# A change to a kernel

A Trainium2 kernel in raw Bass. Each change is traced through the code before it is run; then its result is given, and at the end why.

## The inputs

The reference program's inputs, by name, type and shape:

~~~text
x: float32 [3125, 64]
src: int32 [100000]
dst: int32 [100000]
edge_attr_16: float32 [100000, 16]
edge_attr_32: float32 [100000, 32]
edge_type_3: int32 [100000]
node_type_2: int32 [3125]
L0_gnn_W1: float32 [2, 64, 64]
L0_gnn_b1: float32 [2, 64]
L0_gnn_W2: float32 [2, 64, 64]
L0_gnn_b2: float32 [2, 64]
L0_gnn_W3: float32 [2, 64, 64]
L0_gnn_b3: float32 [2, 64]
L0_gnn_W4: float32 [2, 64, 64]
L0_gnn_b4: float32 [2, 64]
L0_gnn_W5: float32 [3, 16, 64]
L0_gnn_b5: float32 [3, 64]
L1_gnn_We: float32 [32, 64]
L1_gnn_be: float32 [64]
L1_gnn_Wm: float32 [64, 64]
L1_gnn_bm: float32 [64]
~~~

## The kernel

This version passes the check below. Parts that the changes do not touch are left out, as marked.

~~~python
import concourse.bass as bass
from concourse import mybir
from contextlib import ExitStack
N_NODES = 3125
N_EDGES = 100000
C = 64
F0, F1 = 16, 32
T_EDGE = 3
P = 128
NP = 125
NT = N_NODES // NP
CH = 512
TILES = CH // P
CHUNKS = 2 * -(-N_EDGES // (4 * CH))
# ... lines 15 to 23 left out
GROUPS = 5
BOUNDS = (0, 6, 12, 18, 23, 25)
BATCH = 4
# ... lines 27 to 35 left out
EACH = CHUNKS // 2
PAIRS = EACH
# ... lines 38 to 41 left out
PE_EDGES = 2 * P
# ... lines 43 to 57 left out
def gnn_program(nc, t, out):
    f32, bf16, f16, i32 = mybir.dt.float32, mybir.dt.bfloat16, mybir.dt.float16, mybir.dt.int32
    ALU, ACT, AX = mybir.AluOpType, mybir.ActivationFunctionType, mybir.AxisListType
    ctx = ExitStack()
    with ctx:
# ... lines 63 to 85 left out
        ident = sb("ident", [P, P])
# ... lines 87 to 98 left out
        wm = sb("wm", [C + 1, C])
        wm_mean = sb("wm_mean", [C + 1, 1])
# ... lines 101 to 106 left out
        x_sb = sb("x_sb", [NP, NT, C])
# ... lines 108 to 137 left out
        cross = sb("cross", [NP, NT])
# ... lines 139 to 159 left out
        feat = [sb(f"feat{s}", [P, CH]) for s in range(2)]
        featm = [sb(f"featm{s}", [P, CH]) for s in range(2)]
# ... lines 162 to 172 left out
        stage0 = [sb(f"stage0_{s}", [P, TILES, 2 * C]) for s in range(2)]
        before, y, down, mexp = h3d, q2_sb, msg, run
# ... lines 175 to 183 left out
        pair_of = stage0[0][:, :, :].rearrange("p j c -> p (j c)")[0:CHUNKS, 0:PE_EDGES]
        whole, rest = (stage0[1][:, :, :].rearrange("p j c -> p (j c)")[0:CHUNKS, q * PE_EDGES:(q + 1) * PE_EDGES] for q in range(2))
# ... lines 186 to 191 left out
        slots, parts = ([zeros[:, :].bitcast(f16)[:, b * PAIR_EDGES:(b + 1) * PAIR_EDGES] for b in at]
                        for at in (range(SLOTS), range(SLOTS, SLOTS + 2)))
# ... lines 194 to 197 left out
        both_parts = typed[0][0:NP, :, :, :].rearrange("p a i c -> p (a i c)").bitcast(bf16)
        table0 = [part.rearrange("p (i c) -> p i c", c=2 * C)
                  for part in (both_parts[:, 0:NT * 2 * C], both_parts[:, NT * 2 * C:2 * NT * 2 * C], ntype_all[:, :].bitcast(bf16)[:, 0:NT * 2 * C])]
        left0 = typed[1][0:NP, :, :, :].rearrange("p a i c -> p (a i c)").rearrange("p (i c) -> p i c", c=2 * C)
        H_by_table = H[:, :, C:3 * C].rearrange("p i (c w) -> p i w c", w=2)
        def by_table(ap):
            return ap.rearrange("p i (w c) -> p i w c", w=2)
        feat1 = feat + featm
        relu = relu + [prod[0][:, :]]
        own = [b[:, :, :].rearrange("p j c -> p (j c)") for b in inj]
        acc, x1 = (typed[0][0:NP, a, :, :] for a in range(2))
        got0_all = typed[1][:, 0, :, :]
        got0, across = got0_all[0:NP, :, :], typed[1][0:NP, 1, :, :]
        x1_centred = across
        sq, centred = H[:, :, 2 * C:3 * C], H[:, :, 3 * C:4 * C]
        cut0 = sb("cut0", [NP, C])
        mean = sb("mean", [NP, NT])
        var = sb("var", [NP, NT])
        std = sb("std", [NP, NT])
        rstd = sb("rstd", [NP, NT])
# ... lines 218 to 224 stand in the diff
        wide = [pb(f"wide{s}", 2 * CH) for s in range(2)]
        bank = [pb(f"bank{b}", CH) for b in range(4)]
        q_sum = [wide[0][:, s * CH:(s + 1) * CH] for s in range(2)]
        p_pick = [wide[1][:, s * CH:(s + 1) * CH] for s in range(2)]
        p_inj, p_num, p_prob, p_out0 = bank
        p_m, p_decay, p_out1 = bank[0:3], bank[3], wide[0]
        p_hot = [wide[1][:, s * CH:(s + 1) * CH] for s in range(2)]
        s_const, s_nodes, s_edges = sem("s_const"), sem("s_nodes"), sem("s_edges")
        s_w24, s_w31 = sem("s_w24"), sem("s_w31")
        s_wzero, s_weights, s_ones = sem("s_wzero"), sem("s_weights"), sem("s_ones")
        s_keys, s_iota, s_zeros = sem("s_keys"), sem("s_iota"), sem("s_zeros")
        s_half, s_signs = sem("s_half"), sem("s_signs")
        s_typed, s_proj, s_sel = sem("s_typed"), sem("s_proj"), sem("s_sel")
        s_h24, s_h3, s_rowlists, s_lists = sem("s_h24"), sem("s_h3"), sem("s_rowlists"), sem("s_lists")
        s_row_i, s_end, s_shift = sem("s_row_i"), sem("s_end"), sem("s_shift")
        s_first_i, s_last_i, s_injzero, s_inj = sem("s_first_i"), sem("s_last_i"), sem("s_injzero"), sem("s_inj")
        s_fix, s_fixed, s_mbcol, s_mbps, s_mb_i = sem("s_fix"), sem("s_fixed"), sem("s_mbcol"), sem("s_mbps"), sem("s_mb_i")
        s_vec, s_fix_row = sem("s_vec"), sem("s_fix_row")
        s_idx = sems("s_idx")
        got_rows = [sem(f"got_rows_{b}") for b in range(RING)]
# ... lines 245 to 251 left out
        run_ready, runT, staged, stored = sems("run_ready"), sems("runT"), sems("staged"), sems("stored")
        s_cut, s_square, s_squared, s_var, s_sqrt, s_x1, s_x1_out = (sem("s_cut"), sem("s_square"), sem("s_squared"),
                                                                      sem("s_var"), sem("s_sqrt"), sem("s_x1"), sem("s_x1_out"))
        s_got = [sem(f"s_got_{g}") for g in range(GROUPS)]
        z_ready, relu_ready = sems("z_ready"), sems("relu_ready")
        first_ready, before_ready, y_ready, own_relu = sems("first_ready"), sems("before_ready"), sems("y_ready"), sems("own_relu")
        updown_ready, decay_ready, expm_ready = sems("updown_ready"), sems("decay_ready"), sems("expm_ready")
        mexp_ready, s_run, n_run, max_out = sems("mexp_ready"), sems("s_run"), sems("n_run"), sems("max_out")
        s_ones1 = sem("s_ones1")
        feat1_in = feat_in + inj_in
        feat1_base = [64 * EACH, 64 * EACH, 16 * EACH, 16 * EACH]
        s_slot_rows, s_slots = sem("s_slot_rows"), sem("s_slots")
        s_rounded, s_left = sem("s_rounded"), sem("s_left")
        slots_in, parts_in = [sem(f"slots_in_{b}") for b in range(SLOTS)], sems("parts_in")
        hot_ready, picked, own_ready = sems("hot_ready"), sems("picked"), sems("own_ready")
        s_mb, s_maxwide, s_maxps, s_dmx, s_wgt = (sem("s_mb"), sem("s_maxwide"),
                                                                  sem("s_maxps"), sem("s_dmx"), sem("s_wgt"))
        s_feats, s_fT, s_fTsb, s_y = sem("s_feats"), sem("s_fT"), sem("s_fTsb"), sem("s_y")
        block = ctx.enter_context(nc.Block())
        def chunk_of(c):
            return (c % 2, c // 2, c) if 0 <= c < CHUNKS else None
        def nodes_at(g):
            return slice(BOUNDS[g], BOUNDS[g + 1])
        def size(g):
            return BOUNDS[g + 1] - BOUNDS[g]
        def group_of(i):
# ... lines 278 to 283 stand in the diff
        def rows_to(c):
            return sum(16 * 2 * tiles_of(k) for k in range(c % RING, c + 1, RING))
        def rows_of_stage0(b):
            return rows_to(max(range(b, CHUNKS, RING)))
        copies0 = [len(range(s, UNITS, 2)) for s in range(2)]
        slots0 = [16 * len(range(b, UNITS, SLOTS)) for b in range(SLOTS)]
        def columns_of(u):
            return min(2, PICKS - 2 * u) * PE_EDGES
        def rows_of_unit(u):
            first, last = PICKED[2 * u:2 * u + 2][0], PICKED[2 * u:2 * u + 2][-1]
            rows = d_pick[first:last + 1:max(last - first, 1), :].rearrange("(o a) e -> o a e", o=1)
            return rows.to_broadcast([P, columns_of(u) // PE_EDGES, PE_EDGES])
        def piece_of(tile):
            return next(p for p, (a, b) in enumerate(PIECES) if a <= tile < b)
        def first_piece(u):
            return piece_of(u * NT)
        def last_piece(u):
            return piece_of(u * NT + NT - 1)
        hot_base = [len(PIECES), 0]
        def slots_of_unit(u):
            return pick_slots[u % SLOTS][:, 0:columns_of(u)].rearrange("p (a e) -> p a e", e=PE_EDGES)
# ... lines 305 to 308 left out
        def _(sp):
# ... lines 310 to 317 left out
            all_idx = t["src"].rearrange("(c p) k -> p c k", p=P)
# ... lines 319 to 322 left out
            of_chunk = t["src"].rearrange("(c p) k -> c p k", p=P)
            for b in range(2):
                sp.dma_start(src_rows[b], of_chunk[:, b * C:(b + 1) * C, :]).then_inc(s_const, 16)
            sp.dma_start(ident[:, :], t["ident"]).then_inc(s_const, 16)
# ... lines 327 to 336 left out
            for dst, src in ((d_keep, keep_r), (d_pen, pen_r), (d_type, type_r)):
                sp.dma_start(dst.rearrange("a (p b) -> (a p) b", p=P), src[:, :]).then_inc(s_lists, 16)
# ... lines 339 to 342 left out
            sp.wait_ge(s_ones, 3)
# ... lines 344 to 357 left out
            sp.dma_start(wm[0:C, :], t["Wm"]).then_inc(s_weights, 16)
            sp.dma_start(wm[C:C + 1, :], t["bm"]).then_inc(s_weights, 16)
# ... lines 360 to 366 left out
            def load_features0(s, r, of_edge):
                wait(sp, masked[s], r)
                for h in range(2):
                    sp.dma_start(types[s][h * C:(h + 1) * C, :],
                                 d_type[:, bass.ds(of_edge[h], CH)].to_broadcast([C, CH])).then_inc(feat_in[s], 16)
                    sp.dma_start(feat[s][h * C:h * C + T_EDGE * F0, :],
# ... lines 373 to 400 left out
            sp.dma_start(x_sb[:, :, :], t["x"].rearrange("(p i) c -> p i c", i=NT)).then_inc(s_fixed, 16)
# ... lines 402 to 437 left out
            sp.wait_ge(s_ones1, 1)
# ... lines 439 to 442 left out
            for g in range(GROUPS):
                sp.wait_ge(s_x1, g + 1)
                for a, b in ((0, WHOLE), (WHOLE, NP)):
                    sp.dma_start(d_x1.rearrange("(p i) c -> p i c", i=NT)[a:b, nodes_at(g), :], x1[a:b, nodes_at(g), :]).then_inc(s_x1_out, 16)
# ... lines 447 to 455 left out
            for s in range(2):
                sp.wait_ge(stored[s], 16 * 2 * EACH)
            sp.dma_start(cut1[:, :, :], d_run1[CUT_ROW:CUT_ROW + 1, :].rearrange("a (q c) -> a q c", q=2).to_broadcast([NP, 2, C])).then_inc(s_cut, 16)
            for g in range(GROUPS):
                sp.wait_ge(s_x1, GROUPS + g + 1)
                sp.dma_start(out.rearrange("(p i) c -> p i c", i=NT)[:, nodes_at(g), :], x1[:, nodes_at(g), :]).then_inc(s_x1_out, 16)
            sp.wait_ge(s_x1_out, 3 * 16 * GROUPS)
        @block.gpsimd
        def _(pool):
            pool.iota(node_i[:, :], pattern=[[1, NT]], base=0, channel_multiplier=NT).then_inc(s_iota, 1)
            pool.iota(lane_i[:, :], pattern=[[0, 1]], base=0, channel_multiplier=HALF).then_inc(s_iota, 1)
            pool.iota(slot_i[:, :], pattern=[[1, KT]], base=0, channel_multiplier=KT).then_inc(s_iota, 1)
            pool.iota(pick_i[:, :], pattern=[[NP, NT]], base=0, channel_multiplier=1).then_inc(s_iota, 1)
# ... lines 469 to 473 left out
            for s in range(2):
                pool.memset(feat[s][:, :], 1.0).then_inc(s_ones, 1)
            pool.memset(ones[:, :], 1.0).then_inc(s_ones, 1)
# ... lines 477 to 480 left out
            def gather0(c):
# ... lines 482 to 487 left out
                for h in range(2):
                    for j in range(tiles_of(c)):
                        at = h * TILES + j
                        pool.indirect_dma_start(out=ring[c % RING][:, j, h, :], out_offset=None, in_=d_h24,
                                                in_offset=bass.IndirectOffsetOnAxis(ap=idx[:, c, at:at + 1], axis=0)).then_inc(got_rows[c % RING], 16)
            def gather1(c):
                if c >= RING1:
                    pool.wait_ge(z_ready[c % 2], (c - RING1) // 2 + 1)
                for h in range(2):
                    for j in range(PE_J):
                        at = h * TILES + j
                        pool.indirect_dma_start(out=rows1[c % RING1][:, j, h, :], out_offset=None, in_=d_x1,
                                                in_offset=bass.IndirectOffsetOnAxis(ap=idx[:, c, at:at + 1], axis=0)).then_inc(got_rows[c % RING1], 16)
            pool.wait_ge(s_h24, 32)
            for c in range(AHEAD):
                gather0(c)
            pool.wait_ge(s_injzero, 16 * ZEROS)
            pool.wait_ge(s_first_i, 1)
            for i in range(NT):
                pool.indirect_dma_start(out=d_inj, out_offset=bass.IndirectOffsetOnAxis(ap=first_i[:, i:i + 1], axis=0),
                                        in_=H_all[:, i, 3 * C:4 * C], in_offset=None).then_inc(s_inj, 16)
            for c in range(AHEAD, CHUNKS):
                gather0(c)
            pool.wait_ge(s_last_i, 1)
            pool.wait_ge(s_lists, 96)
            for s in range(2):
                pool.wait_ge(stored[s], 16 * (CHUNKS // 2))
# ... lines 515 to 520 stand in the diff
            pool.wait_ge(s_mb_i, 1)
            for s in range(2):
                pool.wait_ge(max_out[s], 32 * (CHUNKS // 2))
            for q, of_edge in ((1, d_before), (2, d_own)):
                pool.indirect_dma_start(out=max_ab[:, q:q + 1], out_offset=None, in_=of_edge,
                                        in_offset=bass.IndirectOffsetOnAxis(ap=mb_i[:, 0:1], axis=0)).then_inc(s_mb, 16)
            for s in range(2):
                pool.wait_ge(stored[s], 16 * 2 * EACH)
            pool.indirect_dma_start(out=cross_all, out_offset=None, in_=d_run1,
                                    in_offset=bass.IndirectOffsetOnAxis(ap=cross_i[:, 0:1], axis=0)).then_inc(s_fix, 16)
            for i in range(NT):
                pool.indirect_dma_start(out=H_all[:, i, 0:2 * C], out_offset=None, in_=d_run1,
                                        in_offset=bass.IndirectOffsetOnAxis(ap=last1_i[:, i:i + 1], axis=0)).then_inc(s_got[group_of(i)], 16)
        @block.scalar
        def _(act):
            act.wait_ge(s_half, 1)
            act.wait_ge(s_keys, 16)
            for n, i in enumerate(range(NT_DVE, NT)):
                if n >= 2:
                    act.wait_ge(s_signs, n - 1)
                act.activation(sign[n % 2][:, :], keys[:, :], ACT.Sign, bias=node_half[:, i:i + 1],
# ... lines 542 to 565 left out
            def copy_q2(s, r, c):
                act.wait_ge(q2_ready[s], r + 1)
                wait(act, msg_ready[s], r)
                act.activation(q2_sb[s][:, :], q_sum[s], ACT.Copy).then_inc(q2_copied[s], 1)
# ... lines 570 to 579 left out
            def store0(s, r, c):
                act.wait_ge(runT[s], r + 1)
                wait(act, stored[s], 16 * r)
                act.activation(stage0[s][:, :, :].rearrange("p j c -> p (j c)"), p_out0[:, :], ACT.Copy).then_inc(staged[s], 1)
                act.wait_ge(staged[s], r + 1)
                act.dma_start(d_run0[bass.ds(2 * CH * c, 2 * CH), :].rearrange("(p j h) c -> p j (h c)", j=TILES, h=2),
                              stage0[s][:, :, :]).then_inc(stored[s], 16)
            for u in range(PICK_LEAD):
                copy_picked(u)
            for c in range(CHUNKS - 2):
                for work, d in ((exponents, -1), (copy_keep, 0), (widen, -1), (copy_q2, 0)):
                    if chunk_of(c + d):
                        work(*chunk_of(c + d))
                for u in range(PICK_LEAD, UNITS):
                    if last_piece(u) == AHEAD_PIECES + c + 1:
                        copy_picked(u)
                if chunk_of(c - 2):
                    store0(*chunk_of(c - 2))
            for work, back in ((exponents, 3), (copy_keep, 2), (widen, 3), (copy_q2, 2), (store0, 4), (exponents, 2), (widen, 2),
                               (copy_keep, 1), (copy_q2, 1), (exponents, 1), (store0, 3), (widen, 1), (store0, 2), (store0, 1)):
                work(*chunk_of(CHUNKS - back))
            def square_and_root(g, first):
# ... lines 602 to 608 stand in the diff
                act.activation(sq[:, at, :], src, ACT.Square).then_inc(s_squared, 1)
                act.wait_ge(s_var, first + g + 1)
                act.activation(std[:, at], var[:, at], ACT.Sqrt).then_inc(s_sqrt, 1)
            for g in range(GROUPS):
                square_and_root(g, 0)
            act.wait_ge(s_x1, GROUPS)
            act.activation(table[0][:, 0:NT, :], x1, ACT.Copy).then_inc(s_rounded, 1)
            act.wait_ge(s_left, 3)
            act.activation(table[1][:, 0:NT, :], across, ACT.Copy).then_inc(s_rounded, 1)
            def messages(s, r, c):
                act.wait_ge(z_ready[s], r + 1)
                if c >= 3:
                    act.wait_ge(max_out[1 - s], 32 * ((c - 3) // 2 + 1))
                act.activation(relu[c % 3][C:P, :], p_m[c % 3][C:P, :], ACT.Relu).then_inc(own_relu[s], 1)
                act.wait_ge(own_relu[s], r + 1)
                act.activation(p_m[c % 3][:, :], p_m[c % 3][:, :], ACT.Relu).then_inc(relu_ready[s], 1)
            def decays(s, r, c):
                act.wait_ge(y_ready[s], r + 1)
                act.activation(up[s], y[s][:, :], ACT.Relu).then_inc(updown_ready[s], 1)
                act.activation(down[s][:, :], y[s][:, :], ACT.Relu, scale=-1.0).then_inc(updown_ready[s], 1)
                wait(act, n_run[s], r)
                act.wait_ge(updown_ready[s], 2 * r + 2)
                act.activation(expm[s][:, :], down[s][:, :], ACT.Exp, scale=-1.0).then_inc(expm_ready[s], 1)
            def decay(s, r, c):
                if c > 0:
                    act.wait_ge(n_run[1 - s], r + s)
                act.activation(p_decay[:, :], up[s], ACT.Exp, scale=-1.0).then_inc(decay_ready[s], 1)
            def store_max(s, r, c):
                act.wait_ge(own_relu[s], r + 1)
                for of_edge, values in ((d_before, before[s][C:P, :]), (d_own, relu[c % 3][C:P, :])):
                    act.dma_start(of_edge.rearrange("(c e) a -> c (e a)", c=C)[:, bass.ds(c * CH, CH)],
                                  values).then_inc(max_out[s], 16)
            def store1(s, r, c):
                act.wait_ge(stored[s], 16 * (EACH + r))
                for q in range(2):
                    act.wait_ge(runT[s], EACH + 2 * r + q + 1)
                    act.activation(stage1[s][:, :, :, q, :], p_out1[:, q * CH:(q + 1) * CH].rearrange("p (j h c) -> p j h c", j=TILES, h=2),
                                   ACT.Copy).then_inc(staged[s], 1)
# ... lines 647 to 660 stand in the diff
                if g >= 2:
                    act.wait_ge(s_y, g - 1)
                for _, n, a, b in batches(g):
                    act.wait_ge(s_fT, batches_to[g] + n + 1)
                    act.activation(featsT[g % 2][n][0:C, 0:(b - a) * NP], bank[n][0:C, 0:(b - a) * NP], ACT.Copy).then_inc(s_fTsb, 1)
                square_and_root(g, GROUPS)
        @block.tensor
        def _(pe):
            pe.wait_ge(s_w24, 32)
            for i in range(NT):
                if i * NP in (0, FIRST):
                    pe.wait_ge(s_typed, 4 if i else 2)
                if i >= 4:
                    pe.wait_ge(s_sel, i - 3)
                for k in range(2):
                    ins = pe.matmul(bank[i % 4][0:NP, 0:2 * C], x_typed[k][:, i * NP:(i + 1) * NP], w_nodes[:, k, C:3 * C],
                                    start=(k == 0), stop=(k == 1))
                ins.then_inc(s_proj, 1)
            pe.wait_ge(s_w31, 64)
            for i in range(NT):
# ... lines 681 to 688 left out
            pe.matmul(wide[0][0:NP, 0:1], shift, end[:, NT - 1:NT], start=True, stop=True).then_inc(s_shift, 1)
            pe.wait_ge(s_ones, 3)
# ... lines 691 to 697 left out
            def add_rows(s, c, which):
                rows = [ring[c % RING][:, j, :, :].rearrange("p h c -> p (h c)") for j in range(TILES)]
                for j in range(tiles_of(c)):
                    ins = pe.matmul(q_sum[s][:, j:CH:TILES], rows[j][:, which:4 * C:2], ident[:, :], is_transpose=True,
                                    start=False, stop=True, skip_group_check=True)
                if c in PICKED:
                    n = PICKED.index(c)
                    at = n % 2 * PE_EDGES + which * P
                    ins = pe.matmul(q_sum[s][:, PE_J:CH:TILES], ident[:, :], picked_sb[n // 2 % PICK_RING][:, at:at + P],
# ... lines 707 to 720 left out
            def project0(s, r, c):
                pe.wait_ge(masked[s], r + 1)
                wait(pe, q2_copied[s], r)
                pe.matmul(q_sum[s], w5[:, :], featm[s][:, :], start=True, stop=True)
# ... lines 725 to 729 left out
            def turn_inj(s, r, c):
# ... lines 731 to 733 left out
                for j in range(TILES):
                    ins = pe.matmul(p_inj[:, j:CH:TILES], inj[s][:, j, :], ident[:, :], is_transpose=True,
# ... lines 736 to 740 left out
            def numerator(s, r, c):
# ... lines 742 to 744 left out
                for j in range(TILES):
                    ins = pe.matmul(p_num[:, j * P:(j + 1) * P], prod[s][:, j:CH:TILES], ident[:, :], is_transpose=True,
                                    start=True, stop=True)
                ins.then_inc(num_ready[s], 1)
            def turn_prob(s, r, c):
# ... lines 750 to 752 left out
                for j in range(TILES):
                    ins = pe.matmul(p_prob[:, j:CH:TILES], prob_wide[s][:, j, :, :].rearrange("p h c -> p (h c)"), ident[:, :],
                                    is_transpose=True, start=True, stop=True)
                ins.then_inc(probT[s], 1)
            def turn_run(s, r, c):
                pe.wait_ge(run_ready[s], r + 1)
                if c > 0:
                    pe.wait_ge(staged[1 - s], r + s)
                for j in range(TILES):
                    ins = pe.matmul(p_out0[:, j * P:(j + 1) * P], run[s][:, j:CH:TILES], ident[:, :], is_transpose=True,
# ... lines 763 to 767 left out
            for c in range(-1, CHUNKS - 2):
                if AHEAD_PIECES + c + 1 < len(PIECES):
                    pick0(AHEAD_PIECES + c + 1)
                for work, d in ((project0, 1), (turn_inj, 1), (numerator, 0), (difference, 0), (turn_prob, -1), (turn_run, -2)):
                    if chunk_of(c + d):
                        work(*chunk_of(c + d))
            for work, back in ((numerator, 2), (difference, 2), (turn_prob, 3), (turn_run, 4), (turn_inj, 1), (project0, 1),
                               (turn_prob, 2), (numerator, 1), (difference, 1), (turn_run, 3), (turn_run, 2), (turn_prob, 1), (turn_run, 1)):
                work(*chunk_of(CHUNKS - back))
            def project1(s, r, c):
# ... lines 778 to 782 left out
                for j in range(PE_J):
                    pe.matmul(p_m[c % 3][:, j:CH:TILES], rows1[c % RING1][:, j, :, :].rearrange("p h c -> p (h c)"), ident[:, :],
# ... lines 785 to 787 left out
                for h in range(2):
                    at = s * PE_EDGES + h * P
                    ins = pe.matmul(p_m[c % 3][:, PE_J:CH:TILES], merge[:, h, :], own[u % 2][:, at:at + P],
                                    start=False, stop=True, skip_group_check=True)
                ins.then_inc(z_ready[s], 1)
            def pick(u, half):
                s = u % 2
                pe.wait_ge(hot_ready[s], hot_base[s] + 2 * (u // 2) + half + 1)
                if half == 0:
                    pe.wait_ge(own_ready[s], copies0[s] + u // 2)
                for k in range(half * KHALF, KT if half else KHALF):
                    for q in range(3):
                        ins = pe.matmul(p_hot[s], table[q][:, SPLIT * k:SPLIT * (k + 1), :].rearrange("p b c -> p (b c)"), hot[s][:, k, :],
                                        start=(k == 0 and q == 0), stop=(k == KT - 1 and q == 2), skip_group_check=True)
                if half:
                    ins.then_inc(picked[s], 1)
            def turn1(s, r, c):
                for q, (src, ready) in enumerate(((run_s[s], s_run[s]), (run_n[s], n_run[s]))):
                    pe.wait_ge(ready, r + 1)
                    if c > 0:
                        pe.wait_ge(staged[1 - s], EACH + 2 * (r + s) - 1 + q)
                    for j in range(TILES):
# ... lines 810 to 815 stand in the diff
            for c in range(-2, CHUNKS + 1):
                u, half = (c + 4) // 2, c % 2
                if u < PAIRS:
                    pick(u, half)
                if c >= CHUNKS - 4:
                    turn1(*chunk_of(c - 1))
                if c + 2 < CHUNKS:
# ... lines 823 to 833 stand in the diff
                    wait(pe, s_fTsb, batches_to[g])
                    for k in range(a, b):
# ... lines 836 to 848 stand in the diff
        def _(dve):
            linked = [0]
            def then(ins):
                linked[0] += 1
                ins.then_inc(s_vec, 1)
                dve.wait_ge(s_vec, linked[0])
            def nodes_of(ap):
                return ap.unsqueeze(2).to_broadcast([NP, ap.shape[1], C])
            def channels_of(ap, tiles=NT):
                return ap.unsqueeze(1).to_broadcast([NP, tiles, C])
            def edge_row(edge):
                then(dve.tensor_scalar(in_row[:, :], edge[:, :], float(HALF), float(1 - 2 * HALF), ALU.is_ge, ALU.mult))
                then(dve.scalar_tensor_tensor(tmp_n[:, :], edge[:, :], 2.0, in_row[:, :], ALU.mult, ALU.add))
            dve.memset(zeros[:, :], 0.0).then_inc(s_zeros, 1)
            dve.wait_ge(s_iota, 4)
            dve.tensor_copy(lane[:, :], lane_i[:, :])
            then(dve.tensor_copy(node[:, :], node_i[0:NP, :]))
            dve.tensor_scalar(node_half[:, :], node[:, :], -1.0, -0.5, ALU.mult, ALU.add).then_inc(s_half, 1)
            dve.wait_ge(s_keys, 16)
            for i in range(NT_DVE):
# ... lines 869 to 878 left out
            then(dve.tensor_tensor(w24[:, :, :, 0], w24[:, :, :, 0], w24[:, :, :, 1], ALU.subtract))
# ... lines 880 to 894 left out
            then(dve.tensor_tensor(dst_step[:, :], prev_i[:, :], dst_i[:, :], ALU.subtract))
# ... lines 896 to 900 left out
            then(dve.tensor_scalar(cross[:, :], node[:, :], mid[:, 1:2], mid_same[:, :], ALU.is_equal, ALU.mult))
            then(dve.tensor_scalar(not_cross[:, :], cross[:, :], -1.0, 1.0, ALU.mult, ALU.add))
# ... lines 903 to 921 left out
            then(dve.tensor_copy(shift[:, 1:NP], ident[0:NP, 0:NP - 1]))
            then(dve.tensor_copy(slot_of[:, :], slot_i[:, :]))
            for i in range(NT):
                dve.wait_ge(s_got[group_of(i)], 16 * size(group_of(i)))
# ... lines 926 to 935 left out
            then(dve.scalar_tensor_tensor(tmp_n[:, :], last[:, :], float(-HALF), cross[:, :], ALU.add, ALU.mult))
            dve.tensor_reduce(mb_col[:, :], tmp_n[:, :], AX.X, ALU.add).then_inc(s_mbcol, 1)
            dve.wait_ge(s_mbcol, 1)
            dve.wait_ge(s_shift, 1)
            then(dve.tensor_copy(start[:, 0:1], wide[0][0:NP, 0:1]))
# ... lines 941 to 960 left out
            for h in range(2):
                for b in range(SPLIT):
                    at = slice(b * C, (b + 1) * C)
                    then(dve.tensor_copy(merge[at, h, h * C:(h + 1) * C], ident[at, at]))
            dve.wait_ge(s_rounded, 1)
            dve.tensor_tensor(by_table(left0), H_by_table, by_table(table0[0]), ALU.subtract).then_inc(s_left, 1)
            dve.wait_ge(s_rounded, 2)
            dve.tensor_tensor(table0[2], left0, table0[1], ALU.subtract).then_inc(s_left, 1)
# ... lines 969 to 978 left out
            def score_parts(s, r, c):
                dve.wait_ge(num_ready[s], r + 1)
                dve.tensor_reduce(score[s][:, :, :, :].rearrange("p j h a -> p (j h a)"), p_num[:, :].rearrange("p (e c) -> p e c", c=C),
                                  AX.X, ALU.add).then_inc(score_ready[s], 1)
                dve.wait_ge(score_ready[s], r + 1)
                dve.tensor_reduce(top[s][:, :, :], score[s][:, :, :, :], AX.X, ALU.max).then_inc(softmax_step[s], 1)
                dve.wait_ge(softmax_step[s], 3 * r + 1)
                wait(dve, exps_ready[s], r)
                dve.tensor_tensor(diff[s][:, :, :, :], score[s][:, :, :, :], top[s][:, :, :].unsqueeze(3), ALU.subtract).then_inc(diff_ready[s], 1)
            def mask(s, r, c):
                dve.wait_ge(feat_in[s], 16 * 4 * (r + 1))
                wait(dve, q4_ready[s], r)
                dve.scalar_tensor_tensor(featm[s][:, :], types[s][:, :], type_of_row[:, :], feat[s][:, :],
# ... lines 992 to 999 left out
            def products(s, r, c):
# ... lines 1001 to 1003 left out
                dve.scalar_tensor_tensor(prod[s][:, :], h3d[s][:, :], 0.25, q_sum[s], ALU.mult, ALU.mult).then_inc(prod_ready[s], 1)
            def probabilities(s, r, c):
                dve.wait_ge(exps_ready[s], r + 1)
                dve.tensor_reduce(total[s][:, :, :], expo[s][:, :, :, :], AX.X, ALU.add).then_inc(softmax_step[s], 1)
# ... lines 1008 to 1025 left out
            for c in range(-1, CHUNKS - 2):
                for work, d in ((score_parts, -1), (mask, 1), (expand, 0), (products, 0), (probabilities, -1), (message_sums, -2)):
                    if chunk_of(c + d):
                        work(*chunk_of(c + d))
                if AHEAD_PIECES + c + 2 < len(PIECES):
                    one_hot0(AHEAD_PIECES + c + 2)
            for work, back in ((score_parts, 3), (mask, 1), (expand, 2), (products, 2), (probabilities, 3), (message_sums, 4),
                               (score_parts, 2), (expand, 1), (probabilities, 2), (message_sums, 3), (products, 1),
                               (message_sums, 2), (score_parts, 1), (probabilities, 1), (message_sums, 1)):
                work(*chunk_of(CHUNKS - back))
            def normalise(src, g, first):
                at = nodes_at(g)
                dve.wait_ge(s_squared, first + g + 1)
                then(dve.tensor_reduce(var[:, at], sq[:, at, :], AX.X, ALU.add))
                dve.tensor_scalar(var[:, at], var[:, at], 1.0 / C, LN_EPS, ALU.mult, ALU.add).then_inc(s_var, 1)
                dve.wait_ge(s_sqrt, first + g + 1)
                then(dve.reciprocal(rstd[:, at], std[:, at]))
                return dve.tensor_tensor(x1[:, at, :], src, nodes_of(rstd[:, at]), ALU.mult)
            def layer_norm(src, g):
                at = nodes_at(g)
                then(dve.tensor_reduce(mean[:, at], src, AX.X, ALU.add))
                then(dve.tensor_scalar(mean[:, at], mean[:, at], 1.0 / C, None, ALU.mult))
                dve.tensor_tensor(centred[:, at, :], src, nodes_of(mean[:, at]), ALU.subtract).then_inc(s_square, 1)
                return normalise(centred[:, at, :], g, 0)
            for s in range(2):
                dve.memset(feat[s][:, :], 1.0)
                dve.memset(featm[s][:, :], 1.0)
# ... lines 1053 to 1055 left out
            def one_hot(u, half):
                s = u % 2
                if half == 0:
                    dve.wait_ge(slots_in[u % SLOTS], slots0[u % SLOTS] + 16 * (u // SLOTS + 1))
                    dve.wait_ge(picked[s], UNITS + u // 2)
                for k in range(half * KHALF, KT if half else KHALF):
                    ins = dve.tensor_scalar(hot[s][:, k, :], slots[u % SLOTS][0:NP, :], slot_of[0:NP, k:k + 1], None, ALU.is_equal)
                ins.then_inc(hot_ready[s], 1)
            def of_part(u):
# ... lines 1065 to 1068 left out
                dve.scalar_tensor_tensor(own[s], parts[s], half_sum[:, 1:2], p_hot[s], ALU.is_equal, ALU.mult).then_inc(own_ready[s], 1)
            for q in range(3):
                then(dve.memset(table[q][:, NT:, :], 0.0))
            for u in range(2):
                for half in range(2):
                    one_hot(u, half)
            dve.wait_ge(s_sel, 2 * NT)
            dve.wait_ge(s_fixed, 32)
            then(dve.tensor_tensor(acc[:, :, :], x_sb[:, :, :], H[:, :, 0:C], ALU.add))
            dve.wait_ge(s_cut, 16)
            then(dve.tensor_tensor(across, channels_of(cut0[:, :]), nodes_of(cross[:, :]), ALU.mult))
            dve.tensor_tensor(acc[:, :, :], acc[:, :, :], across, ALU.add).then_inc(s_ones1, 1)
            dve.wait_ge(s_ones1, 1)
            for g in range(GROUPS):
                at = nodes_at(g)
                dve.wait_ge(s_got[g], 2 * 16 * size(g))
                then(dve.tensor_tensor(acc[:, at, :], acc[:, at, :], got0[:, at, :], ALU.add))
                layer_norm(acc[:, at, :], g).then_inc(s_x1, 1)
            dve.wait_ge(s_x1, GROUPS)
            dve.wait_ge(s_rounded, 3)
            dve.tensor_tensor(across, x1, table[0][:, 0:NT, :], ALU.subtract).then_inc(s_left, 1)
            dve.wait_ge(s_rounded, 4)
            dve.tensor_tensor(table[2][:, 0:NT, :], across, table[1][:, 0:NT, :], ALU.subtract).then_inc(s_left, 1)
            def maxima(s, r, c):
                dve.wait_ge(relu_ready[s], r + 1)
                wait(dve, max_out[s], 32 * r)
                dve.wait_ge(keep_in[s], 32 * (EACH + r + 1))
# ... lines 1096 to 1102 left out
                dve.tensor_tensor_scan(before[s][:, 1:CH], p_m[c % 3][:, 0:CH - 1], keep[s][:, 1:CH], before[s][:, 0:1],
                                       ALU.max, ALU.add).then_inc(before_ready[s], 1)
                dve.wait_ge(before_ready[s], r + 1)
                wait(dve, updown_ready[s], 2 * r)
                dve.tensor_tensor(y[s][:, :], p_m[c % 3][:, :], before[s][:, :], ALU.subtract).then_inc(y_ready[s], 1)
            def summands(s, r, c):
                dve.wait_ge(expm_ready[s], r + 1)
                dve.wait_ge(before_ready[s], r + 1)
                dve.scalar_tensor_tensor(mexp[s][:, :], p_m[c % 3][:, :], EPS, expm[s][:, :],
                                         ALU.add, ALU.mult).then_inc(mexp_ready[s], 1)
            def sums(s, r, c):
                first = c == 0
                dve.wait_ge(decay_ready[s], r + 1)
                dve.wait_ge(runT[s], EACH + 2 * r)
                if not first:
                    dve.wait_ge(s_run[1 - s], r + s)
                dve.tensor_tensor_scan(run_s[s][:, :], p_decay[:, :], expm[s][:, :], run_s[1 - s][:, CH - 1:CH],
                                       ALU.mult, ALU.add).then_inc(s_run[s], 1)
                dve.wait_ge(mexp_ready[s], r + 1)
                if not first:
# ... lines 1123 to 1129 stand in the diff
                    maxima(*chunk_of(c))
                if c >= 1:
                    summands(*chunk_of(c - 1))
                u, half = (c + 6) // 2, c % 2
                if u < PAIRS:
# ... lines 1135 to 1146 stand in the diff
            dve.tensor_copy(max_ab_wide[:, :, :], max_ab[:, 0:2].unsqueeze(2).to_broadcast([C, 2, NP])).then_inc(s_maxwide, 1)
            dve.wait_ge(s_maxps, 1)
            then(dve.tensor_copy(mx[:, :, :], bank[2][0:NP, 0:2 * C].rearrange("p (q c) -> p q c", q=2)))
            then(dve.tensor_tensor(mm[:, :], mx[:, 0, :], mx[:, 1, :], ALU.max))
            dve.tensor_tensor(dmx[:, :, :], mx[:, :, :], mm[:, :].unsqueeze(1).to_broadcast([NP, 2, C]), ALU.subtract).then_inc(s_dmx, 1)
            dve.wait_ge(s_wgt, 1)
            dve.wait_ge(s_cut, 32)
            dve.wait_ge(s_fix, 16)
            dve.tensor_tensor(cut1[:, :, :], cut1[:, :, :], wgt[:, 0:1, :].to_broadcast([NP, 2, C]), ALU.mult)
            then(dve.tensor_tensor(cross_sums, cross_sums, wgt[:, 1:2, :].to_broadcast([NP, 2, C]), ALU.mult))
# ... lines 1157 to 1176 stand in the diff
                    normalised(g - 1)
            normalised(GROUPS - 1)
def kernel(x, src, dst, edge_attr_16, edge_attr_32, edge_type_3, node_type_2,
           L0_gnn_W1, L0_gnn_b1, L0_gnn_W2, L0_gnn_b2, L0_gnn_W3, L0_gnn_b3, L0_gnn_W4, L0_gnn_b4,
           L0_gnn_W5, L0_gnn_b5, L1_gnn_We, L1_gnn_be, L1_gnn_Wm, L1_gnn_bm):
    import numpy as np
    import concourse.bacc as bacc
    from concourse.bass_utils import run_bass_kernel_spmd as run
    def padded(a, value):
        return np.concatenate([np.asarray(a), np.full(EP - N_EDGES, value, np.int32)])
    def features(a):
        a = np.asarray(a).T
        return np.concatenate([a, np.zeros((a.shape[0], EP - N_EDGES), a.dtype)], axis=1)
    dst_p = padded(dst, N_NODES)
    src_p = padded(src, 0)
    row = np.arange(P) % C
    type_of_row = np.where(row < T_EDGE * F0, row // F0, np.where(row < T_EDGE * (F0 + 1), row - T_EDGE * F0, -1))
    arrays = {
        "x": x, "xT": np.asarray(x).T,
        "src": src_p.reshape(2, CHUNKS, P, TILES).transpose(1, 2, 0, 3).reshape(CHUNKS * P, 2 * TILES),
        "dst": dst_p.reshape(ROWS, ROW),
# ... lines 1198 to 1209 left out
        "ident": np.eye(P, dtype=np.float32),
# ... lines 1211 to 1222 left out
~~~

## The check

Each version is built for the chip and then run in the instruction-level simulator with its race detector on. The run must end, and the outputs must be finite and agree with the reference within bounds. A version can fail by a data race, a semaphore race, a deadlock, NaN or inf, wrong values, a read of memory that it has not written, or a refusal by the build. The simulator fills memory that was never written with NaN and refuses most reads of bytes that still belong to an earlier tile.

## Change 1, to the kernel above

~~~diff
--- before.py
+++ after.py
@@ -218,7 +218,9 @@
         got1 = H[:, :, 0:2 * C].rearrange("p i (q c) -> p i q c", q=2)
         cut1, mx, dmx, wgt = (b[:, :].bitcast(f32)[:, 0:2 * C].rearrange("p (q c) -> p q c", q=2) for b in le)
         mm = sign[0][:, :].bitcast(f32)[:, 0:C]
-        featsT = [[b[0:C + 1, 0:BATCH * NP] for b in pair] for pair in (feat, featm)]
+        x_flat = x_sb[:, :, :].rearrange("p i c -> p (i c)")
+        featsT = [[b.rearrange("p j c -> p (j c)")[0:C + 1, 0:BATCH * NP] for b in (stage0[0][:, :, :], stage0[1][:, :, :])],
+                  [x_flat[0:C + 1, n * BATCH * NP:(n + 1) * BATCH * NP] for n in range(2)]]
         cross_all = prod[1][:, 0:2 * C]
         cross_sums = cross_all[0:NP, :].rearrange("p (q c) -> p q c", q=2)
         base = typed[1][0:NP, 0, :, :]
@@ -278,6 +280,10 @@
             return sum(i >= b for b in BOUNDS[1:])
         def batches(g):
             return [(g, n, a, min(a + BATCH, size(g))) for n, a in enumerate(range(0, size(g), BATCH))]
+        Y_AT = ((0, 0), (0, BOUNDS[1]), (1, 0), (1, BOUNDS[3] - BOUNDS[2]), (0, BOUNDS[2]))
+        def y_of(g, a, b):
+            half, at = Y_AT[g]
+            return wide[half][0:NP, (at + a) * C:(at + b) * C]
         batches_to = [sum(len(batches(k)) for k in range(g)) for g in range(GROUPS + 1)]
         def tiles_of(c):
             return PE_J if c in PICKED else TILES
@@ -515,6 +521,10 @@
             for i in range(NT):
                 pool.indirect_dma_start(out=got0_all[:, i, :], out_offset=None, in_=d_run0,
                                         in_offset=bass.IndirectOffsetOnAxis(ap=last_i[:, i:i + 1], axis=0)).then_inc(s_got[group_of(i)], 16)
+            pool.wait_ge(s_ones1, 1)
+            for n in range(4):
+                pool.wait_ge(s_ones, 3 + n)
+                pool.memset(featsT[n // 2][n % 2][C:C + 1, :], 1.0).then_inc(s_ones, 1)
             pool.wait_ge(s_x1_out, 2 * 16 * GROUPS)
             for c in range(CHUNKS):
                 gather1(c)
@@ -602,7 +612,7 @@
                 at = nodes_at(g)
                 if first:
                     act.wait_ge(s_y, g + 1)
-                    src = wide[g % 2][0:NP, 0:size(g) * C].rearrange("p (i c) -> p i c", c=C)
+                    src = y_of(g, 0, size(g)).rearrange("p (i c) -> p i c", c=C)
                 else:
                     act.wait_ge(s_square, g + 1)
                     src = centred[:, at, :]
@@ -647,14 +657,16 @@
                 act.wait_ge(staged[s], EACH + 2 * r + 2)
                 act.dma_start(d_run1[bass.ds(2 * CH * c, 2 * CH), :].rearrange("(p j h) c -> p (j h c)", j=TILES, h=2),
                               stage1[s][:, :, :, :, :].rearrange("p j h q c -> p (j h q c)")).then_inc(stored[s], 16)
-            for c in range(-2, CHUNKS + 1):
-                if 0 <= c < CHUNKS:
+            for c in range(-2, CHUNKS - 3):
+                if c >= 0:
                     for work in (decays, store_max, decay):
                         work(*chunk_of(c))
                 if c >= 1:
                     store1(*chunk_of(c - 1))
-                if c + 2 < CHUNKS:
-                    messages(*chunk_of(c + 2))
+                messages(*chunk_of(c + 2))
+            for work, back in ((decays, 3), (store_max, 3), (decay, 3), (store1, 4), (decays, 2), (decay, 2), (messages, 1),
+                               (store1, 3), (store_max, 2), (decays, 1), (decay, 1), (store_max, 1), (store1, 2), (store1, 1)):
+                work(*chunk_of(CHUNKS - back))
             act.wait_ge(s_dmx, 1)
             act.activation(wgt[:, :, :], dmx[:, :, :], ACT.Exp).then_inc(s_wgt, 1)
             for g in range(GROUPS):
@@ -810,6 +822,9 @@
                         ins = pe.matmul(p_out1[:, q * CH + j * P:q * CH + (j + 1) * P], src[:, j:CH:TILES], ident[:, :],
                                         is_transpose=True, start=True, stop=True)
                     ins.then_inc(runT[s], 1)
+            def residual(g):
+                for k in range(size(g)):
+                    pe.matmul(y_of(g, k, k + 1), ident[0:NP, 0:NP], x1_centred[:, BOUNDS[g] + k, :], start=True, stop=True)
             pe.wait_ge(s_left, 4)
             for half in range(2):
                 pick(0, half)
@@ -823,11 +838,18 @@
                     project1(*chunk_of(c + 2))
                 if 1 <= c < CHUNKS - 4:
                     turn1(*chunk_of(c - 1))
+                if c == CHUNKS - 2:
+                    for g in (2, 3):
+                        residual(g)
             pe.wait_ge(s_maxwide, 1)
             for b in range(2):
                 ins = pe.matmul(bank[2][0:NP, b * C:(b + 1) * C], max_ab_wide[:, b, :], ident[0:C, 0:C],
                                 start=True, stop=True)
             ins.then_inc(s_maxps, 1)
+            pe.wait_ge(staged[1], 4 * EACH - EACH)
+            for g in (0, 1, 4):
+                residual(g)
+            pe.wait_ge(s_ones, 7)
             for g in range(GROUPS):
                 pe.wait_ge(s_feats, g + 1)
                 for _, n, a, b in batches(g):
@@ -836,13 +858,10 @@
                         ins = pe.matmul(bank[n][0:C, (k - a) * NP:(k - a + 1) * NP], acc[:, BOUNDS[g] + k, :], ident[0:NP, 0:NP], is_transpose=True,
                                         start=True, stop=True)
                     ins.then_inc(s_fT, 1)
-                if g >= 2:
-                    pe.wait_ge(s_x1, GROUPS + g - 1)
                 for _, n, a, b in batches(g):
                     pe.wait_ge(s_fTsb, batches_to[g] + n + 1)
                     for k in range(a, b):
-                        pe.matmul(wide[g % 2][0:NP, k * C:(k + 1) * C], ident[0:NP, 0:NP], x1_centred[:, BOUNDS[g] + k, :], start=True, stop=True)
-                        ins = pe.matmul(wide[g % 2][0:NP, k * C:(k + 1) * C], featsT[g % 2][n][:, (k - a) * NP:(k - a + 1) * NP], wm[:, :],
+                        ins = pe.matmul(y_of(g, k, k + 1), featsT[g % 2][n][:, (k - a) * NP:(k - a + 1) * NP], wm[:, :],
                                         start=False, stop=True, skip_group_check=True)
                 ins.then_inc(s_y, 1)
         @block.vector
@@ -1123,7 +1142,7 @@
                     dve.wait_ge(n_run[1 - s], r + s)
                 dve.tensor_tensor_scan(run_n[s][:, :], p_decay[:, :], mexp[s][:, :], run_n[1 - s][:, CH - 1:CH],
                                        ALU.mult, ALU.add).then_inc(n_run[s], 1)
-            for c in range(-2, CHUNKS + 1):
+            for c in range(-2, CHUNKS - 1):
                 if c % 2 == 0 and (c + 2) // 2 < PAIRS:
                     of_part((c + 2) // 2)
                 if 0 <= c < CHUNKS:
@@ -1135,12 +1154,17 @@
                     one_hot(u, half)
                 if c >= 1:
                     sums(*chunk_of(c - 1))
-            then(dve.tensor_reduce(wm_mean[:, :], wm[:, :], AX.X, ALU.add))
-            then(dve.tensor_scalar(wm_mean[:, :], wm_mean[:, :], 1.0 / C, None, ALU.mult))
-            then(dve.tensor_scalar(wm[:, :], wm[:, :], wm_mean[:, :], None, ALU.subtract))
-            then(dve.tensor_reduce(mean[:, :], x1, AX.X, ALU.add))
-            then(dve.tensor_scalar(mean[:, :], mean[:, :], 1.0 / C, None, ALU.mult))
-            then(dve.tensor_tensor(x1_centred, x1, nodes_of(mean[:, :]), ALU.subtract))
+                if c == CHUNKS - 5:
+                    then(dve.tensor_reduce(mean[:, :], x1, AX.X, ALU.add))
+                if c == CHUNKS - 4:
+                    then(dve.tensor_scalar(mean[:, :], mean[:, :], 1.0 / C, None, ALU.mult))
+                    then(dve.tensor_tensor(x1_centred, x1, nodes_of(mean[:, :]), ALU.subtract))
+                if c == CHUNKS - 3:
+                    then(dve.tensor_reduce(wm_mean[:, :], wm[:, :], AX.X, ALU.add))
+                    then(dve.tensor_scalar(wm_mean[:, :], wm_mean[:, :], 1.0 / C, None, ALU.mult))
+                    then(dve.tensor_scalar(wm[:, :], wm[:, :], wm_mean[:, :], None, ALU.subtract))
+            for work, back in ((summands, 2), (sums, 2), (maxima, 1), (summands, 1), (sums, 1)):
+                work(*chunk_of(CHUNKS - back))
             dve.wait_ge(s_mb, 32)
             then(dve.tensor_tensor(max_ab[:, 0:1], before[1][0:C, CH - 1:CH], p_m[(CHUNKS - 1) % 3][0:C, CH - 1:CH], ALU.max))
             then(dve.tensor_tensor(max_ab[:, 1:2], max_ab[:, 1:2], max_ab[:, 2:3], ALU.max))
@@ -1157,20 +1181,17 @@
             then(dve.tensor_tensor(cross_sums, cross_sums, cut1[:, :, :], ALU.add))
             then(dve.reciprocal(mm[:, :], cross_sums[:, 0, :]))
             then(dve.tensor_tensor(mm[:, :], mm[:, :], cross_sums[:, 1, :], ALU.mult))
-            for n in range(2):
-                dve.memset(feat[n][C:C + 1, :], 1.0)
-                then(dve.memset(featm[n][C:C + 1, :], 1.0))
-            then(dve.tensor_tensor(base, channels_of(mm[:, :]), nodes_of(cross[:, :]), ALU.mult))
-            then(dve.tensor_tensor(base, base, x1, ALU.add))
             def features_of(g):
                 at = nodes_at(g)
+                then(dve.tensor_tensor(base[:, at, :], channels_of(mm[:, :], size(g)), nodes_of(cross[:, at]), ALU.mult))
+                then(dve.tensor_tensor(base[:, at, :], base[:, at, :], x1[:, at, :], ALU.add))
                 dve.wait_ge(s_got[g], 3 * 16 * size(g))
                 then(dve.reciprocal(acc[:, at, :], got1[:, at, 0, :]))
                 then(dve.tensor_tensor(acc[:, at, :], got1[:, at, 1, :], acc[:, at, :], ALU.mult))
                 dve.tensor_tensor(acc[:, at, :], base[:, at, :], acc[:, at, :], ALU.add).then_inc(s_feats, 1)
             def normalised(g):
                 dve.wait_ge(s_y, g + 1)
-                normalise(wide[g % 2][0:NP, 0:size(g) * C].rearrange("p (i c) -> p i c", c=C), g, GROUPS).then_inc(s_x1, 1)
+                normalise(y_of(g, 0, size(g)).rearrange("p (i c) -> p i c", c=C), g, GROUPS).then_inc(s_x1, 1)
             for g in range(GROUPS):
                 features_of(g)
                 if g >= 1:
~~~

### Trace

1. The diff in order.
   - `featsT` moves from `feat`/`featm` to `stage0[0..1]` (even groups) and two 500-column spans of `x_sb` (odd groups).
   - New `Y_AT`/`y_of` place all five groups in `wide[0]`/`wide[1]`.
   - Pool gains four one-partition memsets on `s_ones`, giving 4..7.
   - `square_and_root` reads `y_of`.
   - The ScalarE layer-1 loop ends at c=94 and gains an explicit tail.
   - PE gains `residual(g)`: groups 2 and 3 at c=96; groups 0, 1 and 4 after a `staged[1]` wait; then `pe.wait_ge(s_ones, 7)`.
   - In PE's group loop, the `s_x1` wait and the residual matmul beside each weight matmul are removed.
   - The VectorE loop ends at c=96, with the mean, `x1_centred` and `wm` work at c=93..95 and a tail after it.
   - VectorE's memsets go, `base` is built per group, and `normalised` reads `y_of`.

2. Constants: CHUNKS = 2·49 = 98 and EACH = 49. Group sizes are 6, 6, 6, 5, 2. Batches per group are 2, 2, 2, 2, 1, so `batches_to` = 0, 2, 4, 6, 8, 9.

3. Do the `featsT` shapes fit? `stage0` has 4·128 = 512 columns, of which 500 are used. `x_flat` has 25·64 = 1600 columns, of which 1000 are used, on 65 of 125 partitions. They fit.

4. Are the ones rows written safely? Before the memsets Pool waits for `stored[s]` at 16·49, so layer-0 stores from `stage0` have landed. It also waits `s_ones1`, which fires after VectorE has read `x_sb` under `then`. The memsets wait 3, 4, 5, 6 and raise to 7; PE waits 7. An earlier wait for 3 still needs the three first memsets. The printed lines close this; further aliases of `stage0` or `x_sb` may stand in left-out lines.

5. Does the new ScalarE tail deadlock? Its order after c=94 is decays 95, store_max 95, decay 95, store1 94, decays 96, decay 96, messages 97, store1 95, store_max 96, decays 97, decay 97, store_max 97, store1 96, store1 97.
   - decays(96) needs `y_ready` from maxima(96) at VectorE c=96, which needs messages(96), issued at c=94.
   - decay(96) needs `n_run[1]` ≥ 48, from sums(95) at VectorE c=96. That needs turn1(93), which PE issues at c=94 once store1(92) has staged.
   - messages(97) needs `max_out[0]` ≥ 32·48, which store_max(94) supplies.
   - maxima(97) needs `max_out[1]` ≥ 32·48, which store_max(95) supplies.
   - sums(97) needs turn1(95), which PE issues at c=96.
   
   No cycle appears.

6. Is `x1_centred` ready, and `p_hot` free, when residual(2) and residual(3) run? At c=96 PE has issued turn1(95), which waits for sums(95). VectorE issues that at c=96, after `x1_centred` completed under `then` at c=94. The last `of_part`, u=48, is also at c=94, earlier on VectorE, and the last `pick` is at c=93. Ordered.

7. Is `wide[0]` free for residuals 0, 1 and 4? `staged[1]` reaches 49 + 2·49 = 147, and the wait is 4·49 − 49 = 147. So store1(97) has read both halves of `p_out1`, and store1(96) came earlier on ScalarE. Closed.

8. Layout of `y_of`: group 0 takes `wide[0]` columns 0..384, group 1 takes 384..768, group 4 takes 768..896. Group 2 takes `wide[1]` 0..384 and group 3 takes 384..704. A bank holds 512 fp32 columns. Tile 8 starts at 512, so no 64-column matmul crosses a bank. Groups 0 and 1 share the first bank of `wide[0]`, groups 1 and 4 share its second, and groups 2 and 3 share the first bank of `wide[1]`.

9. Does the residual survive until the weight matmul adds to it? Each `residual` tile runs `pe.matmul(y_of(g, k, k + 1), ident[0:NP, 0:NP], ..., start=True, stop=True)`. The Trainium skill's page on PSUM says that a matmul with `first_mm` clears the written-bits of the whole 2 KiB bank on the quadrants it writes, leaving the data. A later matmul without the flag overwrites wherever the bit is clear. All these matmuls write partitions 0..124, hence all four quadrants.
   - First bank of `wide[0]`: group 0, k=0 sets bits on columns 0..63. Then k=1 clears the bank and sets only 64..127. This goes on through group 0, k=5 and group 1, k=0. After group 1, k=1 only columns 448..511 keep set bits.
   - Second bank: group 1, k=2..5 and group 4, k=0..1 leave bits only on 832..895.
   - `wide[1]`: group 2 and then group 3, k=0..1 leave only 448..511 in the first bank; group 3, k=2..4 leave only 640..703 in the second.

10. The consumer is `pe.matmul(y_of(g, k, k + 1), featsT[g % 2][n]..., wm[:, :], start=False, stop=True, skip_group_check=True)`. For group 0, k=0 the bits on columns 0..63 are clear, so the product replaces the residual. The same holds for k=1..5. A middle tile, group 1, k=1 at 448..511, does accumulate. The last, group 4, k=1 at 832..895, accumulates too. Only four of 25 node tiles keep `x1_centred`; 21 lose it. The old code put the start matmul directly before its partner on the same columns, so the bits were still set.

11. Does anything restore those bits? Between `residual` and the weight matmuls PE runs turn1(96), turn1(97), the `bank[2]` matmuls and the `bank[n]` transposes. The later turn1 calls write `p_out1`, which is `wide[0]`, before residuals 0, 1 and 4. None of these sets bits on residual columns afterwards. ScalarE and VectorE do not change the bits. The values stay finite, but `normalised` divides a vector without its residual by its own deviation and stores it as output.

12. What did the removed `s_x1` wait guard? VectorE's last read in normalised(0) is of `wide[0]` columns 0..384, after `s_sqrt`. PE's group 1 writes columns 384..512 of that bank after `s_fTsb` ≥ 3. That count comes from a ScalarE copy following Sqrt(0), and nothing makes it wait for VectorE's final multiply. The bytes are disjoint, but bank and quadrants are the same, and the Trainium skill counts TensorE writing against VectorE reading there as a collision. Groups 2 and 3 repeat it. This is a second fault, resting on unordered accesses to one bank at different columns.

13. Is the per-group `base` safe? `features_of(g)` reads x1 of its own group before `normalised(g)` rewrites it, and every step but the last, which signals `s_feats`, is under `then`. The last x1 gather completed long before. Closed.

14. Weighing. The tail order and the new buffers hold on the printed lines. The lost residual occurs on every schedule, in 21 of 25 tiles, and gives finite outputs far from the reference. The bank sharing between VectorE's read and PE's next group could be reported earlier as a conflict; it depends on whether different columns of one bank count. The certain fault is ranked first, so the forecast is wrong values, with a bank conflict as the main alternative.

Verdict before the run: it gives wrong values (chance of passing: 6 in 100).

### Result

The version failed with a data race.

~~~text
PsumBankConflict: PSUM bank conflict (core 0): PE WRITE(wide0) and the earlier DVE READ(wide0) both use PSUM bank 0, partitions 0-31, and nothing orders them: the earlier instruction is DVE instruction #3253 and engine PE is only synchronized with DVE instructions through #3251.
Prior Instruction I-28351 : DVE TensorTensor wait:S[s_vec]>=118 out=[dt.float32@typed0_set+1600:[[3200, 125], [1, 384]]] in=[dt.float32@wide0_set:[[1024, 125], [1, 384]], dt.float32@rstd_set:[[25, 125], [1, 6], [0, 64]]] op=AluOpType.mult  update:S[s_x1]++1
Current Instruction I-21027 :  PE Matmult wait:S[s_fTsb]>=3 out=[dt.float32@wide0_set+384:[[1024, 125], [1, 64]]] in=[dt.float32@wm_set:[[64, 65], [1, 64]], dt.float32@x_sb_set:[[1600, 65], [1, 125]]] start_tensor_calc=False stop_tensor_calc=True tile_size=(128, 128) tile_position=(0, 0) 
~~~

## Trying a fix

Step 12: DVE #3253 is normalised(0)'s multiply on `wide0` columns 0..383; PE's write at +384, behind `s_fTsb` >= 3, knows DVE only through #3251. `Y_AT` must separate neighbouring groups by bank. The residual loss of steps 9-11 needs one `start` per bank.

~~~diff
--- before.py
+++ after.py
@@ -281,5 +281,5 @@
         def batches(g):
             return [(g, n, a, min(a + BATCH, size(g))) for n, a in enumerate(range(0, size(g), BATCH))]
-        Y_AT = ((0, 0), (0, BOUNDS[1]), (1, 0), (1, BOUNDS[3] - BOUNDS[2]), (0, BOUNDS[2]))
+        Y_AT = ((0, 0), (0, CH // C), (1, 0), (1, CH // C), (0, BOUNDS[1]))
         def y_of(g, a, b):
             half, at = Y_AT[g]
@@ -825,5 +825,6 @@
             def residual(g):
                 for k in range(size(g)):
-                    pe.matmul(y_of(g, k, k + 1), ident[0:NP, 0:NP], x1_centred[:, BOUNDS[g] + k, :], start=True, stop=True)
+                    pe.matmul(y_of(g, k, k + 1), ident[0:NP, 0:NP], x1_centred[:, BOUNDS[g] + k, :],
+                              start=(k == 0 and g < GROUPS - 1), stop=True, skip_group_check=True)
             pe.wait_ge(s_left, 4)
             for half in range(2):
~~~

Groups 0 to 3 get one bank each. Group 4 takes columns 384..511 beside group 0, exactly filling 512; its writes follow `s_feats` >= 5, issued after normalised(2). One clearing matmul per bank precedes all other residuals there, so their bits survive for the weight products. Group 4 depends on residual(0) running first, as the loop (0, 1, 4) does. The remaining risk is a later fault that this report hid, such as an alias in left-out lines. Chance of passing: 84 in 100.

The patched version passed the check.

The run confirms both hunks together, neither alone; the patched version was not run on a chip. The patch cures the conflict, adding no wait and giving up no overlap. The forecast's "its writes follow `s_feats` >= 5" fits only group 4's weight matmuls: residual(4) comes earlier, before the group loop. "`Y_AT` must separate neighbouring groups by bank" is too strong, since a wait on `s_x1` could also order the read.

## Why change 1 failed

The rule is bank sharing: the Trainium skill's PSUM page counts a TensorE write and a VectorE read at the same time on one bank and quadrant as a collision, disjoint columns included. The earlier kernel gave neighbouring groups different banks through `wide[g % 2]`, and held a bank's return with `pe.wait_ge(s_x1, GROUPS + g - 1)`.

For the residual the rule is that `start=True` clears the written-bits of the whole bank on the quadrants it writes. Before the change each start matmul stood directly before its partner. A run on the chip can go wrong: an overlap raises `PSUM_COLLISION`, and colliding reads mostly return wrong data.

The trace in hindsight. Step 12 named the pair and the missing order. Step 14 went wrong in ranking it below the lost residual because "it depends on whether different columns of one bank count". The PSUM rule that step 12 had just cited settles that they do. Wrong values appear only when outputs are compared after the run, while the race detector stops at group 1's first weight matmul.

Steps 9 to 11 recount correctly: per-tile `start=True` leaves four of 25 residual tiles with set bits. That fault was not run to a comparison, and no run separates it from the conflict. The patched version does not have it: `start=(k == 0 and g < GROUPS - 1)` clears each bank once, before its other residual tiles are written.

To carry over. When a PSUM output layout is repacked and a wait is dropped, list every pair of groups sharing a 2 KiB bank in the same 32-partition quadrant and find the semaphore edge from the last engine read of one to the first matmul of the other that comes after that read, whatever the columns. Rank a conflict the race detector reports mid-run before wrong values found at the final comparison.
